# Moving the first pair of one-hot lookups of the next chunk into the current chunk, with matching changes to the transpose schedule and the waits

A Trainium2 kernel in raw Bass, reviewed for correctness before it was run.

## The reference

~~~python
import numpy as np
import jax
import jax.numpy as jnp
def _softmax(x, axis=-1):
    return jax.nn.softmax(x, axis=axis)
def _gelu(x):
    return jax.nn.gelu(x, approximate=True)
def _silu(x):
    return jax.nn.silu(x)
def _sigmoid(x):
    return jax.nn.sigmoid(x)
def _layernorm(x, axis=-1, eps=1e-05):
    m = jnp.mean(x, axis=axis, keepdims=True)
    v = jnp.var(x, axis=axis, keepdims=True)
    return (x - m) / jnp.sqrt(v + eps)
def _scatter_add(tgt, idx, src, axis=0):
    return tgt.at[idx].add(src)
def _segment_sum(src, seg, n):
    return jax.ops.segment_sum(src, seg, n)
kernel_name = 'mk_dlrm_tower_d1_rec_r8_a581c6'
def setup_inputs(seed: int=0):
    np.random.seed(seed)
    _w = jnp.asarray
    def _rec_inputs():
        import jax
        import jax.numpy as jnp
        _tk = jax.random.key(seed)
        ids = jnp.stack([jax.random.randint(jax.random.fold_in(_tk, 200 + f), (2048,), 0, v, jnp.int32) for f, v in enumerate([1250, 125000, 12500, 1250, 1000, 1250, 1250, 12500, 1250, 1000, 1250, 1000, 1000, 12500, 1000, 1250, 1250, 12500, 12500, 1250, 1000, 1000, 1250, 12500, 12500, 1000])], axis=1)
        tbl_0 = 0.05 * jax.random.normal(jax.random.fold_in(_tk, 500 + 0), (1250, 128), jnp.float32)
        tbl_1 = 0.05 * jax.random.normal(jax.random.fold_in(_tk, 500 + 1), (125000, 128), jnp.float32)
        tbl_2 = 0.05 * jax.random.normal(jax.random.fold_in(_tk, 500 + 2), (12500, 128), jnp.float32)
        tbl_3 = 0.05 * jax.random.normal(jax.random.fold_in(_tk, 500 + 3), (1250, 128), jnp.float32)
        tbl_4 = 0.05 * jax.random.normal(jax.random.fold_in(_tk, 500 + 4), (1000, 128), jnp.float32)
        tbl_5 = 0.05 * jax.random.normal(jax.random.fold_in(_tk, 500 + 5), (1250, 128), jnp.float32)
        tbl_6 = 0.05 * jax.random.normal(jax.random.fold_in(_tk, 500 + 6), (1250, 128), jnp.float32)
        tbl_7 = 0.05 * jax.random.normal(jax.random.fold_in(_tk, 500 + 7), (12500, 128), jnp.float32)
        tbl_8 = 0.05 * jax.random.normal(jax.random.fold_in(_tk, 500 + 8), (1250, 128), jnp.float32)
        tbl_9 = 0.05 * jax.random.normal(jax.random.fold_in(_tk, 500 + 9), (1000, 128), jnp.float32)
        tbl_10 = 0.05 * jax.random.normal(jax.random.fold_in(_tk, 500 + 10), (1250, 128), jnp.float32)
        tbl_11 = 0.05 * jax.random.normal(jax.random.fold_in(_tk, 500 + 11), (1000, 128), jnp.float32)
        tbl_12 = 0.05 * jax.random.normal(jax.random.fold_in(_tk, 500 + 12), (1000, 128), jnp.float32)
        tbl_13 = 0.05 * jax.random.normal(jax.random.fold_in(_tk, 500 + 13), (12500, 128), jnp.float32)
        tbl_14 = 0.05 * jax.random.normal(jax.random.fold_in(_tk, 500 + 14), (1000, 128), jnp.float32)
        tbl_15 = 0.05 * jax.random.normal(jax.random.fold_in(_tk, 500 + 15), (1250, 128), jnp.float32)
        tbl_16 = 0.05 * jax.random.normal(jax.random.fold_in(_tk, 500 + 16), (1250, 128), jnp.float32)
        tbl_17 = 0.05 * jax.random.normal(jax.random.fold_in(_tk, 500 + 17), (12500, 128), jnp.float32)
        tbl_18 = 0.05 * jax.random.normal(jax.random.fold_in(_tk, 500 + 18), (12500, 128), jnp.float32)
        tbl_19 = 0.05 * jax.random.normal(jax.random.fold_in(_tk, 500 + 19), (1250, 128), jnp.float32)
        tbl_20 = 0.05 * jax.random.normal(jax.random.fold_in(_tk, 500 + 20), (1000, 128), jnp.float32)
        tbl_21 = 0.05 * jax.random.normal(jax.random.fold_in(_tk, 500 + 21), (1000, 128), jnp.float32)
        tbl_22 = 0.05 * jax.random.normal(jax.random.fold_in(_tk, 500 + 22), (1250, 128), jnp.float32)
        tbl_23 = 0.05 * jax.random.normal(jax.random.fold_in(_tk, 500 + 23), (12500, 128), jnp.float32)
        tbl_24 = 0.05 * jax.random.normal(jax.random.fold_in(_tk, 500 + 24), (12500, 128), jnp.float32)
        tbl_25 = 0.05 * jax.random.normal(jax.random.fold_in(_tk, 500 + 25), (1000, 128), jnp.float32)
        _rk = jax.random.fold_in(_tk, 7)
        r_dense_features = -0.000520686 + 1.00062 * jax.random.normal(jax.random.fold_in(_rk, 101), (2048, 128), jnp.float32)
        W_top1 = 0.0405887 * jax.random.normal(jax.random.fold_in(_tk, 801), (607, 512), jnp.float32)
        W_top2 = 0.0441942 * jax.random.normal(jax.random.fold_in(_tk, 802), (512, 256), jnp.float32)
        W_top3 = 0.0625 * jax.random.normal(jax.random.fold_in(_tk, 803), (256, 1), jnp.float32)
        b_top1 = jnp.zeros((512,), jnp.float32)
        b_top2 = jnp.zeros((256,), jnp.float32)
        return (r_dense_features, ids, tbl_0, tbl_1, tbl_2, tbl_3, tbl_4, tbl_5, tbl_6, tbl_7, tbl_8, tbl_9, tbl_10, tbl_11, tbl_12, tbl_13, tbl_14, tbl_15, tbl_16, tbl_17, tbl_18, tbl_19, tbl_20, tbl_21, tbl_22, tbl_23, tbl_24, tbl_25, W_top1, b_top1, W_top2, b_top2, W_top3)
    r_dense_features, ids, tbl_0, tbl_1, tbl_2, tbl_3, tbl_4, tbl_5, tbl_6, tbl_7, tbl_8, tbl_9, tbl_10, tbl_11, tbl_12, tbl_13, tbl_14, tbl_15, tbl_16, tbl_17, tbl_18, tbl_19, tbl_20, tbl_21, tbl_22, tbl_23, tbl_24, tbl_25, W_top1, b_top1, W_top2, b_top2, W_top3 = _rec_inputs()
    def _L0_rec_setup():
        import jax, jax.numpy as jnp
        import numpy as np
        F = 26
        N = F + 1
        _TRIU_I, _TRIU_J = np.triu_indices(N, k=1)
        key = jax.random.key(seed)
        k1, k2 = jax.random.split(key)
        B, D = (2048, 128)
        dense_features = jax.random.normal(k1, (B, D), dtype=jnp.float32)
        sparse_features = jax.random.normal(k2, (B, F, D), dtype=jnp.float32)
        return {'dense_features': dense_features, 'sparse_features': sparse_features}
    _L0_rec_all = _L0_rec_setup()
    _L0_rec_in = {k: v for k, v in _L0_rec_all.items() if k in ()}
    del _L0_rec_all
    return {'r_dense_features': r_dense_features, 'ids': ids, 'tbl_0': tbl_0, 'tbl_1': tbl_1, 'tbl_2': tbl_2, 'tbl_3': tbl_3, 'tbl_4': tbl_4, 'tbl_5': tbl_5, 'tbl_6': tbl_6, 'tbl_7': tbl_7, 'tbl_8': tbl_8, 'tbl_9': tbl_9, 'tbl_10': tbl_10, 'tbl_11': tbl_11, 'tbl_12': tbl_12, 'tbl_13': tbl_13, 'tbl_14': tbl_14, 'tbl_15': tbl_15, 'tbl_16': tbl_16, 'tbl_17': tbl_17, 'tbl_18': tbl_18, 'tbl_19': tbl_19, 'tbl_20': tbl_20, 'tbl_21': tbl_21, 'tbl_22': tbl_22, 'tbl_23': tbl_23, 'tbl_24': tbl_24, 'tbl_25': tbl_25, 'W_top1': W_top1, 'b_top1': b_top1, 'W_top2': W_top2, 'b_top2': b_top2, 'W_top3': W_top3}
def reference(r_dense_features, ids, tbl_0, tbl_1, tbl_2, tbl_3, tbl_4, tbl_5, tbl_6, tbl_7, tbl_8, tbl_9, tbl_10, tbl_11, tbl_12, tbl_13, tbl_14, tbl_15, tbl_16, tbl_17, tbl_18, tbl_19, tbl_20, tbl_21, tbl_22, tbl_23, tbl_24, tbl_25, W_top1, b_top1, W_top2, b_top2, W_top3):
    import jax
    import jax.numpy as jnp
    def _L0_rec_ref(dense_features, sparse_features):
        import jax, jax.numpy as jnp
        import numpy as np
        F = 26
        N = F + 1
        _TRIU_I, _TRIU_J = np.triu_indices(N, k=1)
        combined = jnp.concatenate([dense_features[:, None, :], sparse_features], axis=1)
        interactions = jnp.einsum('bnd,bmd->bnm', combined, combined)
        interactions_flat = interactions[:, _TRIU_I, _TRIU_J]
        return jnp.concatenate([dense_features, interactions_flat], axis=1)
    e = jnp.stack([tbl_0[ids[:, 0]], tbl_1[ids[:, 1]], tbl_2[ids[:, 2]], tbl_3[ids[:, 3]], tbl_4[ids[:, 4]], tbl_5[ids[:, 5]], tbl_6[ids[:, 6]], tbl_7[ids[:, 7]], tbl_8[ids[:, 8]], tbl_9[ids[:, 9]], tbl_10[ids[:, 10]], tbl_11[ids[:, 11]], tbl_12[ids[:, 12]], tbl_13[ids[:, 13]], tbl_14[ids[:, 14]], tbl_15[ids[:, 15]], tbl_16[ids[:, 16]], tbl_17[ids[:, 17]], tbl_18[ids[:, 18]], tbl_19[ids[:, 19]], tbl_20[ids[:, 20]], tbl_21[ids[:, 21]], tbl_22[ids[:, 22]], tbl_23[ids[:, 23]], tbl_24[ids[:, 24]], tbl_25[ids[:, 25]]], axis=1)
    z = _L0_rec_ref(r_dense_features, e)
    z = z.reshape(z.shape[0], -1)
    h = jnp.concatenate([z, r_dense_features], axis=1)
    h = jnp.maximum(h @ W_top1 + b_top1, 0.0)
    h = jnp.maximum(h @ W_top2 + b_top2, 0.0)
    y = h @ W_top3
    return y
_drawn_inputs = setup_inputs
def setup_inputs(seed=0):
    import zlib
    import numpy as np
    out = dict(_drawn_inputs(seed))
    spreads = {'b_top1': (0.0, 0.1), 'b_top2': (0.0, 0.1)}
    factors = {}
    for name, (base, spread) in spreads.items():
        noise = np.random.default_rng([zlib.crc32(name.encode()), seed]).standard_normal(out[name].shape)
        drawn = base * np.exp(spread * noise) if base else spread * noise
        out[name] = jnp.asarray(drawn.astype(out[name].dtype))
    for name, factor in factors.items():
        out[name] = (out[name] * factor).astype(out[name].dtype)
    return out
~~~

## The kernel before

This version passed the check below.

~~~python
from contextlib import ExitStack
import concourse.bass as bass
from concourse import mybir
BATCH, DIM = 2048, 128
ROWS = (1250, 125000, 12500, 1250, 1000, 1250, 1250, 12500, 1250, 1000, 1250, 1000, 1000, 12500, 1000, 1250,
        1250, 12500, 12500, 1250, 1000, 1000, 1250, 12500, 12500, 1000)
FIELDS = len(ROWS)
SHORT = 1000
GATHERED = [f for f in range(FIELDS) if ROWS[f] != SHORT]
ONE_HOT = [f for f in range(FIELDS) if ROWS[f] == SHORT]
PARTS = 8
PART_ROWS = SHORT // PARTS
VECTORS = FIELDS + 1
TRANSPOSED = len(GATHERED)
DENSE = VECTORS - 1
PAIRS = VECTORS * (VECTORS - 1) // 2
DELTAS = VECTORS // 2
TILE = 128
TILES = 2
CHUNK = TILES * TILE
CHUNKS = BATCH // CHUNK
QUADS = 4
PRODUCT = QUADS * VECTORS
GROUPS = TILE // QUADS
CHUNK_GROUPS = CHUNK // QUADS
BANK = 512
BATCH_VECTORS = BANK // TILE
BATCHES = -(-TRANSPOSED // BATCH_VECTORS)
HOT_FIELDS = BANK // CHUNK
HOT_BATCHES = len(ONE_HOT) // HOT_FIELDS
LAYER = 5
HOT_BUFFERS = 4
BANK_GROUPS = 4
STEP_GROUPS = 2 * BANK_GROUPS
STEPS = GROUPS // STEP_GROUPS
SWING = ONE_HOT[0]
HIDDEN1, HIDDEN2 = 512, 256
PAIR_TILES = 3
PAIR_ROWS = PAIRS // PAIR_TILES
KTILES = PAIR_TILES + 1
MTILES1, MTILES2 = HIDDEN1 // 128, HIDDEN2 // 128
TILE0_AFTER = (1, 3, 4, 5, 6)
TILE0_AFTER_FIRST = (3, 4, 5, 6, 7)
IN_LAYERS = ((), (), (), (0,), (1,))
IN_PRODUCTS = ((2,), (3,), (4,), ())
IN_LAST_PRODUCTS = ((0,), (1, 2), (3, 4), ())
IN_FIRST_PRODUCTS = ((0,), (1,), (2,), (3, 4))
WRAP = VECTORS + DELTAS - 1
SLOT = QUADS * CHUNK_GROUPS
SLOTS = VECTORS * WRAP + (VECTORS + 1) * (VECTORS - 1) + 1
FIRST_SLOT = VECTORS * (WRAP - DELTAS)
def batch_vectors(b, swing):
    return range(b * BATCH_VECTORS, min((b + 1) * BATCH_VECTORS, TRANSPOSED + swing))
def build(nc, dense, ids, ids_of_field, tables, w1, b1, w2, b2, w3, out):
    fp32, fp32r, int32 = mybir.dt.float32, mybir.dt.float32r, mybir.dt.int32
    ALU, ACT = mybir.AluOpType, mybir.ActivationFunctionType
    scratch = nc.dram_tensor("scratch", (SLOTS, QUADS, CHUNK_GROUPS), fp32, kind="Internal").ap()
    with ExitStack() as ctx:
        def sb(name, shape, dt=fp32):
            return ctx.enter_context(nc.sbuf_tensor(name, shape, dt))
        def ps(name, shape):
            return ctx.enter_context(nc.psum_tensor(name, shape, fp32))
        def sem(name):
            return ctx.enter_context(nc.semaphore(name))
        identity = sb("identity", [128, 128])
        ones = sb("ones", [128, 1])
        row_of_int = sb("row_of_int", [128, 1], int32)
        row_of = sb("row_of", [128, 1])
        ids_sb = sb("ids_sb", [TILE, BATCH // TILE, FIELDS], int32)
        index = [sb(f"index{t}", [TILE, FIELDS], int32) for t in range(TILES)]
        hot_ids = sb("hot_ids", [128, len(ONE_HOT), CHUNK], int32)
        one_hot = sb("one_hot", [PART_ROWS, HOT_BUFFERS, PARTS, CHUNK], fp32r)
        high = sb("high", [PART_ROWS, len(ONE_HOT), PARTS, DIM], fp32r)
        low = sb("low", [PART_ROWS, len(ONE_HOT), PARTS, DIM], fp32r)
        rows = [sb(f"rows{t}", [TILE, TRANSPOSED + 1, DIM]) for t in range(TILES)]
        vectors = sb("vectors", [DIM, CHUNK, VECTORS])
        products = sb("products", [128, PRODUCT, CHUNK_GROUPS])
        dense_sb = sb("dense_sb", [DIM, CHUNK])
        features = sb("features", [128, KTILES, CHUNK])
        w1_sb = sb("w1_sb", [128, KTILES, HIDDEN1])
        w2_sb = sb("w2_sb", [128, MTILES1, HIDDEN2])
        w3_sb = sb("w3_sb", [128, MTILES2])
        b1_sb = sb("b1_sb", [128, MTILES1])
        b2_sb = sb("b2_sb", [128, MTILES2])
        hidden1 = sb("hidden1", [128, MTILES1, CHUNK])
        hidden2 = sb("hidden2", [128, MTILES2, CHUNK])
        weighted = sb("weighted", [128, CHUNK])
        y_sb = sb("y_sb", [1, CHUNK])
        part_columns = DIM // CHUNK_GROUPS
        stage = [products[:, h * PARTS * part_columns:(h + 1) * PARTS * part_columns, :]
                 .rearrange("p (k a) g -> p k (a g)", k=PARTS) for h in range(PRODUCT // (PARTS * part_columns))]
        stage += [x[:, :, :].rearrange("p k (h d) -> p (k h) d", d=DIM) for x in (features, hidden1)]
        assert len(stage) == len(ONE_HOT)
        w1_again = hidden2[:, :, :].rearrange("p m n -> p (m n)")
        moved = ps("moved", [128, 2, BANK])
        gram = ps("gram", [128, 2, 2, BANK])
        mlp = ps("mlp", [128, 2, 2, CHUNK])
        ids_loaded = [sem(f"ids_loaded{n}") for n in range(2)]
        hot_ids_loaded = [sem(f"hot_ids_loaded{n}") for n in range(2)]
        dense_loaded = sem("dense_loaded")
        table_loaded = [sem(f"table_loaded{n}") for n in range(len(ONE_HOT))]
        weights_loaded = sem("weights_loaded")
        constants_made = sem("constants_made")
        index_ready = [sem(f"index_ready{t}") for t in range(TILES)]
        rows_loaded = [[sem(f"rows_loaded{t}_{b}") for b in range(BATCHES)] for t in range(TILES)]
        swing_loaded = [sem(f"swing_loaded{t}") for t in range(TILES)]
        high_made = sem("high_made")
        low_made = sem("low_made")
        rows_numbered = sem("rows_numbered")
        hot_ids_shifted = sem("hot_ids_shifted")
        weights_summed = sem("weights_summed")
        dense_kept = sem("dense_kept")
        one_hot_made = sem("one_hot_made")
        batch_ready = sem("batch_ready")
        batch_kept = sem("batch_kept")
        hot_ready = sem("hot_ready")
        hot_kept = sem("hot_kept")
        step_ready = sem("step_ready")
        step_kept = sem("step_kept")
        scratch_written = sem("scratch_written")
        pairs_loaded = sem("pairs_loaded")
        layer_ready = sem("layer_ready")
        layer_kept = sem("layer_kept")
        half_weighted = sem("half_weighted")
        weighted_made = sem("weighted_made")
        out_written = sem("out_written")
        CHUNK_BATCHES = TILES * BATCHES
        CHUNK_STEPS = TILES * STEPS
        assert CHUNK_BATCHES % 2 == CHUNK_STEPS % 2 == HOT_BATCHES % 2 == 0
        SCRATCH_DMAS = 2 * QUADS
        WEIGHTS = 7
        CONSTANTS = 4
        HOT_ID_FIELDS = slice(0, HOT_FIELDS), slice(HOT_FIELDS, len(ONE_HOT))
        assert TRANSPOSED % BATCH_VECTORS and CHUNKS % 2 == 0
        def chunks(engine, chunk):
            chunk(0, True, False, False)
            with engine.Fori(0, CHUNKS // 2 - 1) as pair:
                c = engine.snap(pair * 2 + 1)
                chunk(c, False, False, False)
                c = engine.snap(pair * 2 + 2)
                chunk(c, False, False, True)
            chunk(CHUNKS - 1, False, True, False)
        block = ctx.enter_context(nc.Block())
        @block.sync
        def _(sp):
            def load_dense(c):
                sp.dma_start(dense_sb[:, :], dense[bass.ds(c * DIM, DIM), :]).then_inc(dense_loaded, 16)
            def load_table(n):
                sp.dma_start(stage[n][0:PART_ROWS, :, :],
                             tables[ONE_HOT[n]].rearrange("(p k) d -> p k d", k=PARTS))\
                    .then_inc(table_loaded[n], 16)
            def load_hot_ids(c, n):
                fields = HOT_ID_FIELDS[n]
                width = (fields.stop - fields.start) * CHUNK
                sp.dma_start(hot_ids[:, fields, :].rearrange("p f s -> p (f s)"),
                             ids_of_field[bass.ds(c, 1), fields.start * CHUNK:fields.stop * CHUNK]
                             .broadcast_to([128, width])).then_inc(hot_ids_loaded[n], 16)
            def store_y(at):
                sp.dma_start(out[bass.ds(at, CHUNK), :].rearrange("b o -> o b"), y_sb[:, :]).then_inc(out_written, 16)
            for n, tiles in enumerate((slice(0, TILES), slice(TILES, BATCH // TILE))):
                sp.dma_start(ids_sb[:, tiles, :],
                             ids[tiles.start * TILE:tiles.stop * TILE, :].rearrange("(t p) f -> p t f", p=TILE))\
                    .then_inc(ids_loaded[n], 16)
                if n == 0:
                    load_hot_ids(0, 0)
                    load_table(0)
                    load_hot_ids(0, 1)
                    load_table(1)
            sp.sem_inc(out_written, 16)
            for n in range(2, len(ONE_HOT)):
                load_table(n)
            load_dense(0)
            sp.wait_ge(low_made, HOT_BUFFERS + 1)
            for into, source in (
                (w1_sb[0:PAIR_ROWS, 0:PAIR_TILES, :], w1[0:PAIRS, :].rearrange("(k p) n -> p k n", p=PAIR_ROWS)),
                (w1_sb[:, PAIR_TILES, :], w1[PAIRS:PAIRS + DIM, :]),
                (w1_again, w1[PAIRS + DIM:PAIRS + 2 * DIM, :]),
                (w2_sb[:, :, :], w2.rearrange("(k p) n -> p k n", p=128)),
                (w3_sb[:, :], w3),
                (b1_sb[:, :], b1),
                (b2_sb[:, :], b2),
            ):
                sp.dma_start(into, source).then_inc(weights_loaded, 16)
            def chunk(c, first, last, swing):
                if not last:
                    following = c + 1 if first else sp.snap(c + 1)
                    sp.wait_ge(batch_ready, c * CHUNK_BATCHES + (BATCHES + 1))
                    for n in range(2):
                        load_hot_ids(following, n)
                if not (first or last):
                    at = sp.snap(c * CHUNK - CHUNK)
                    sp.wait_ge(layer_kept, c * LAYER)
                    store_y(at)
                if not last:
                    following = c + 1 if first else sp.snap(c + 1)
                    sp.wait_ge(dense_kept, c + 1)
                    load_dense(following)
                if not first:
                    sp.wait_ge(pairs_loaded, c * 16)
                sp.wait_ge(step_kept, c * CHUNK_STEPS + (2 + CHUNK_STEPS))
                for q in range(QUADS):
                    block_row, block_column = VECTORS * q, VECTORS * (QUADS - 1 - q)
                    for rows_, columns, slot in (
                        ((0, VECTORS - 1), (0, VECTORS - 1), VECTORS * (WRAP - VECTORS + 1)),
                        ((DELTAS + 1, VECTORS), (VECTORS - DELTAS, VECTORS), (VECTORS + 1) * (DELTAS + 1)),
                    ):
                        height, width = rows_[1] - rows_[0], columns[1] - columns[0]
                        into = bass.AP(scratch.tensor, slot * SLOT + q * CHUNK_GROUPS,
                                       [[(VECTORS + 1) * SLOT, height], [VECTORS * SLOT, width], [1, CHUNK_GROUPS]])
                        sp.dma_start(into, products[block_row + rows_[0]:block_row + rows_[1],
                                                    block_column + columns[0]:block_column + columns[1], :])\
                            .then_inc(scratch_written, 16)
                if last:
                    sp.wait_ge(layer_ready, c * LAYER + (2 - LAYER))
                sp.wait_ge(scratch_written, c * (16 * SCRATCH_DMAS) + 16 * SCRATCH_DMAS)
                sp.dma_start(features[0:PAIR_ROWS, 0:PAIR_TILES, :],
                             scratch[FIRST_SLOT:FIRST_SLOT + PAIRS, :, :]
                             .rearrange("(k p) q g -> p k (q g)", p=PAIR_ROWS)).then_inc(pairs_loaded, 16)
            chunks(sp, chunk)
            for c in (CHUNKS - 2, CHUNKS - 1):
                sp.wait_ge(layer_kept, LAYER * (c + 1))
                store_y(c * CHUNK)
            sp.wait_ge(out_written, 16 * (CHUNKS + 1))
        @block.gpsimd
        def _(pool):
            nc.gpsimd.memset(identity[:, :], 0.0).then_inc(constants_made, 1)
            nc.gpsimd.iota(row_of_int[:, :], pattern=[[1, 1]], base=0, channel_multiplier=PARTS)\
                .then_inc(constants_made, 1)
            nc.gpsimd.memset(ones[:, :], 1.0).then_inc(constants_made, 1)
            pool.wait_ge(constants_made, CONSTANTS - 1)
            nc.gpsimd.affine_select(out=identity[:, :], in_=identity[:, :], compare_op=ALU.not_equal, fill=1.0,
                                    base=0, pattern=[[-1, 128]], channel_multiplier=1).then_inc(constants_made, 1)
            def gather(t, b, swing):
                for v in batch_vectors(b, swing):
                    f = (GATHERED + [SWING])[v]
                    pool.indirect_dma_start(
                        rows[t][:, v, :], None, tables[f][:, :],
                        bass.IndirectOffsetOnAxis(ap=index[t][:, f:f + 1], axis=0),
                    ).then_inc(swing_loaded[t] if f == SWING else rows_loaded[t][b], 16)
            for t in range(TILES):
                pool.wait_ge(index_ready[t], 1)
                for b in range(BATCHES):
                    gather(t, b, False)
            batches = pool.alloc_register("batches")
            pool.reg_mov(batches, 1)
            def chunk(c, last, swing):
                for t in range(TILES):
                    for b in range(BATCHES):
                        count = (c - 1) * CHUNK_BATCHES + t * BATCHES + b + 1 if last else pool.snap(batches)
                        if b == 0:
                            pool.wait_ge(index_ready[t], c + 1)
                        pool.wait_ge(batch_ready, count)
                        if not last:
                            pool.reg_add(batches, batches, 1)
                        gather(t, b, swing)
            with pool.Fori(0, CHUNKS // 2 - 1) as pair:
                c = pool.snap(pair * 2 + 1)
                chunk(c, False, False)
                c = pool.snap(pair * 2 + 2)
                chunk(c, False, True)
            chunk(CHUNKS - 1, True, False)
        @block.tensor
        def _(pe):
            def transpose_batch(c, t, b, swing):
                n = t * BATCHES + b
                batch = batch_vectors(b, swing)
                gathers = len(batch_vectors(b, False))
                pe.wait_ge(rows_loaded[t][b], c * (16 * gathers) + 16 * gathers)
                if len(batch) > gathers:
                    pe.wait_ge(swing_loaded[t], c * 8)
                pe.wait_ge(batch_kept, c * CHUNK_BATCHES + (n + 1))
                for m, v in enumerate(batch):
                    last = nc.tensor.transpose(moved[:, n % 2, m * TILE:(m + 1) * TILE], rows[t][:, v, :],
                                               identity[:, :])
                last.then_inc(batch_ready, 1)
            def multiply(c, t, between=lambda s: None):
                pe.wait_ge(batch_kept, c * CHUNK_BATCHES + (2 + (t + 1) * BATCHES))
                if t == 0:
                    pe.wait_ge(hot_kept, c * HOT_BATCHES + (2 + HOT_BATCHES))
                for s in range(STEPS):
                    n = t * STEPS + s
                    pe.wait_ge(step_kept, c * CHUNK_STEPS + (n + 1))
                    for g in range(STEP_GROUPS):
                        at = t * TILE + (s * STEP_GROUPS + g) * QUADS
                        bank, col = divmod(g, BANK_GROUPS)
                        four = vectors[:, at:at + QUADS, :].rearrange("d s v -> d (s v)")
                        last = nc.tensor.matmul(gram[0:PRODUCT, n % 2, bank, col * PRODUCT:(col + 1) * PRODUCT],
                                                four, four, start=True, stop=True)
                    last.then_inc(step_ready, 1)
                    between(s)
            def look_up(c, h, first_chunk, swing):
                j, m = divmod(h, HOT_FIELDS)
                if first_chunk:
                    pe.wait_ge(high_made, h + 1)
                if m == 0 or h == swing:
                    pe.wait_ge(hot_kept, c * HOT_BATCHES + (j + 1))
                pe.wait_ge(one_hot_made, c * len(ONE_HOT) + (h + 1))
                for part in (high, low):
                    if first_chunk and part is low:
                        pe.wait_ge(low_made, h + 1)
                    for k in range(PARTS):
                        last = nc.tensor.matmul(mlp[:, j % 2, m, :], part[:, h, k, :],
                                                one_hot[:, h % HOT_BUFFERS, k, :],
                                                start=(part is high and k == 0),
                                                stop=(part is low and k == PARTS - 1))
                if m == HOT_FIELDS - 1:
                    last.then_inc(hot_ready, 1)
            def layers(c, between, lookups):
                pe.wait_ge(pairs_loaded, c * 16 + 16)
                pe.wait_ge(dense_kept, c + 1)
                if lookups is None:
                    pe.wait_ge(layer_kept, c * LAYER)
                for m in range(MTILES1):
                    if m % 2 == 0 and lookups is not None:
                        pe.wait_ge(hot_kept, lookups * HOT_BATCHES + (2 + HOT_BATCHES - 1 + m // 2))
                    for k in range(KTILES):
                        height = PAIR_ROWS if k < PAIR_TILES else DIM
                        last = nc.tensor.matmul(mlp[:, m // 2, m % 2, :],
                                                w1_sb[0:height, k, m * 128:(m + 1) * 128],
                                                features[0:height, k, :], start=(k == 0), stop=(k == KTILES - 1))
                    if m % 2:
                        last.then_inc(layer_ready, 1)
                    between(m)
                for m in range(MTILES2):
                    for k in range(MTILES1):
                        if m == 0 and k % 2 == 0:
                            pe.wait_ge(layer_kept, c * LAYER + (1 + k // 2))
                        last = nc.tensor.matmul(mlp[:, m, 0, :], w2_sb[:, k, m * 128:(m + 1) * 128],
                                                hidden1[:, k, :], start=(k == 0), stop=(k == MTILES1 - 1))
                    last.then_inc(layer_ready, 1)
                between(4)
            def last_layer(c):
                pe.wait_ge(weighted_made, c + 1)
                nc.tensor.matmul(mlp[0:1, 1, 1, :], ones[:, :], weighted[:, :], start=True, stop=True)\
                    .then_inc(layer_ready, 1)
            def chunk(c, first, last, swing):
                after = TILE0_AFTER_FIRST if first else TILE0_AFTER
                for h in range(swing, len(ONE_HOT)):
                    look_up(c, h, first, swing)
                    if h in after:
                        transpose_batch(c, 0, after.index(h), swing)
                if not (first or last):
                    layers(c - 1, lambda n: [transpose_batch(c, 1, b, swing) for b in IN_LAYERS[n]], c)
                in_products = IN_FIRST_PRODUCTS if first else IN_LAST_PRODUCTS if last else IN_PRODUCTS
                multiply(c, 0, lambda s: [transpose_batch(c, 1, b, swing) for b in in_products[s]])
                if not (first or last):
                    last_layer(c - 1)
                multiply(c, 1)
                if first:
                    pe.wait_ge(weights_summed, 1)
                if last:
                    layers(c - 1, lambda n: None, None)
                    last_layer(c - 1)
            pe.wait_ge(constants_made, CONSTANTS)
            chunks(pe, chunk)
            layers(CHUNKS - 1, lambda n: None, None)
            last_layer(CHUNKS - 1)
        @block.vector
        def _(dve):
            def ready_index(tile, t):
                nc.vector.tensor_copy(index[t][:, :], ids_sb[:, tile, :]).then_inc(index_ready[t], 1)
            def shift_hot_ids(fields):
                nc.vector.tensor_scalar(hot_ids[:, fields, :], hot_ids[:, fields, :], row_of[:, 0:1], None,
                                        ALU.subtract).then_inc(hot_ids_shifted, 1)
            def make_one_hots(h, swing=False):
                skipped = int(swing and h == 0)
                buffer = h % HOT_BUFFERS
                for k in range(PARTS):
                    last = nc.vector.tensor_scalar(one_hot[:, buffer + skipped:buffer + HOT_FIELDS, k, :],
                                                   hot_ids[0:PART_ROWS, h + skipped:h + HOT_FIELDS, :], float(k), None,
                                                   ALU.is_equal)
                last.then_inc(one_hot_made, HOT_FIELDS)
            def keep_lookups(c, first, swing, and_then):
                made = HOT_BUFFERS
                for j in range(HOT_BATCHES):
                    if j == HOT_BATCHES - 1:
                        and_then()
                    dve.wait_ge(hot_ready, c * HOT_BATCHES + (j + 1))
                    v = TRANSPOSED + j * HOT_FIELDS
                    skipped = int(swing and j == 0)
                    nc.vector.tensor_copy(vectors[:, :, v + skipped:v + HOT_FIELDS].rearrange("d s v -> d v s"),
                                          mlp[:, j % 2, skipped:HOT_FIELDS, :]).then_inc(hot_kept, 1)
                    if made < len(ONE_HOT):
                        make_one_hots(made)
                        for h in range(made, made + HOT_FIELDS):
                            if first:
                                split(h)
                        made += HOT_FIELDS
                    if j == 0:
                        dve.wait_ge(dense_loaded, c * 16 + 16)
                        nc.vector.tensor_copy(vectors[:, :, DENSE], dense_sb[:, :])
            def split(h):
                dve.wait_ge(high_made, h + 1)
                nc.vector.tensor_tensor(low[:, h, :, :], stage[h][0:PART_ROWS, :, :],
                                        high[:, h, :, :].bitcast(fp32), ALU.subtract).then_inc(low_made, 1)
            def weigh(c):
                dve.wait_ge(layer_kept, c * LAYER + 3)
                nc.vector.tensor_scalar(weighted[:, :], hidden2[:, 0, :], w3_sb[:, 0:1], None, ALU.mult)\
                    .then_inc(half_weighted, 1)
                dve.wait_ge(half_weighted, c + 1)
                dve.wait_ge(layer_kept, c * LAYER + 4)
                nc.vector.scalar_tensor_tensor(weighted[:, :], hidden2[:, 1, :], w3_sb[:, 1:2], weighted[:, :],
                                               ALU.mult, ALU.add).then_inc(weighted_made, 1)
            dve.sem_inc(hot_kept, 2)
            dve.wait_ge(ids_loaded[0], 16)
            for t in range(TILES):
                ready_index(t, t)
            dve.wait_ge(constants_made, CONSTANTS)
            nc.vector.tensor_copy(row_of[:, :], row_of_int[:, :]).then_inc(rows_numbered, 1)
            dve.wait_ge(rows_numbered, 1)
            for h in range(0, HOT_BUFFERS, HOT_FIELDS):
                n = h // HOT_FIELDS
                dve.wait_ge(hot_ids_loaded[n], 16)
                shift_hot_ids(HOT_ID_FIELDS[n])
                dve.wait_ge(hot_ids_shifted, n + 1)
                make_one_hots(h)
                split(h)
                split(h + 1)
            def chunk(c, first, last, swing):
                tile = c * TILES + TILES
                if not first:
                    tile = dve.snap(tile)
                def next_index(t):
                    if not last:
                        dve.wait_ge(batch_ready, c * CHUNK_BATCHES + (t + 1) * BATCHES)
                        if first and t == 0:
                            dve.wait_ge(ids_loaded[1], 16)
                        ready_index(bass.ds(tile + t, 1), t)
                keep_lookups(c, first, swing, lambda: next_index(0))
                if first:
                    dve.wait_ge(weights_loaded, 16 * WEIGHTS)
                    nc.vector.tensor_tensor(w1_sb[:, PAIR_TILES, :], w1_sb[:, PAIR_TILES, :], w1_again[:, :],
                                            ALU.add).then_inc(weights_summed, 1)
                if not (first or last):
                    weigh(c - 1)
                if not last:
                    for n in range(2):
                        dve.wait_ge(hot_ids_loaded[n], c * 16 + 32)
                    shift_hot_ids(slice(0, len(ONE_HOT)))
                    dve.wait_ge(hot_ids_shifted, c + 3)
                    for h in range(0, HOT_BUFFERS, HOT_FIELDS):
                        make_one_hots(h, swing=not (first or swing))
                next_index(1)
                if not first:
                    dve.wait_ge(layer_ready, c * LAYER + (2 - LAYER))
                nc.vector.tensor_copy(features[:, PAIR_TILES, :].rearrange("d (q g) -> d q g", q=QUADS),
                                      dense_sb[:, :].rearrange("d (g q) -> d q g", q=QUADS)).then_inc(dense_kept, 1)
            chunks(dve, chunk)
            for c in (CHUNKS - 2, CHUNKS - 1):
                weigh(c)
        @block.scalar
        def _(act):
            act.sem_inc(batch_kept, 2)
            act.sem_inc(step_kept, 2)
            def keep_batch(c, t, b, swing):
                n = t * BATCHES + b
                batch = batch_vectors(b, swing)
                act.wait_ge(batch_ready, c * CHUNK_BATCHES + (n + 1))
                nc.scalar.activation(
                    vectors[:, t * TILE:(t + 1) * TILE, batch[0]:batch[-1] + 1].rearrange("d s v -> d v s"),
                    moved[:, n % 2, 0:len(batch) * TILE].rearrange("d (v s) -> d v s", s=TILE), ACT.Copy)\
                    .then_inc(batch_kept, 1)
            def keep_products(c, t, between=lambda s: None):
                for s in range(STEPS):
                    n = t * STEPS + s
                    first = t * GROUPS + s * STEP_GROUPS
                    act.wait_ge(step_ready, c * CHUNK_STEPS + (n + 1))
                    nc.scalar.activation(
                        products[0:PRODUCT, ::-1, first:first + STEP_GROUPS].rearrange("p x (b g) -> p b g x", b=2),
                        gram[0:PRODUCT, n % 2, :, 0:BANK_GROUPS * PRODUCT]
                        .rearrange("p b (g x) -> p b g x", g=BANK_GROUPS), ACT.Copy).then_inc(step_kept, 1)
                    between(s)
            def keep_layers(c, between=lambda n: None):
                between(0)
                for half in range(2):
                    act.wait_ge(layer_ready, c * LAYER + (half + 1))
                    for m in range(2 * half, 2 * half + 2):
                        last = nc.scalar.activation(hidden1[:, m, :], mlp[:, half, m % 2, :], ACT.Relu,
                                                    bias=b1_sb[:, m:m + 1])
                    last.then_inc(layer_kept, 1)
                    if half == 0:
                        between(1)
                        between(2)
                between(3)
                for m in range(MTILES2):
                    act.wait_ge(layer_ready, c * LAYER + (3 + m))
                    nc.scalar.activation(hidden2[:, m, :], mlp[:, m, 0, :], ACT.Relu, bias=b2_sb[:, m:m + 1])\
                        .then_inc(layer_kept, 1)
                between(4)
            def keep_y(c):
                act.wait_ge(layer_ready, c * LAYER + 5)
                act.wait_ge(out_written, c * 16 + 16)
                nc.scalar.activation(
                    y_sb[:, :].rearrange("o (g q) -> o q g", q=QUADS),
                    mlp[0:1, 1, 1, :].rearrange("o (q g) -> o q g", q=QUADS), ACT.Copy).then_inc(layer_kept, 1)
            def chunk(c, first, last, swing):
                for b in range(BATCHES):
                    keep_batch(c, 0, b, swing)
                if not (first or last):
                    keep_layers(c - 1, lambda n: [keep_batch(c, 1, b, swing) for b in IN_LAYERS[n]])
                if not first:
                    act.wait_ge(scratch_written, c * (16 * SCRATCH_DMAS))
                in_products = IN_FIRST_PRODUCTS if first else IN_LAST_PRODUCTS if last else IN_PRODUCTS
                keep_products(c, 0, lambda s: [keep_batch(c, 1, b, swing) for b in in_products[s]])
                if not (first or last):
                    keep_y(c - 1)
                keep_products(c, 1)
                if first:
                    act.wait_ge(weights_loaded, 16 * WEIGHTS)
                if last:
                    keep_layers(c - 1)
                    keep_y(c - 1)
            for h in range(len(ONE_HOT)):
                act.wait_ge(table_loaded[h], 16)
                nc.scalar.activation(high[:, h, :, :], stage[h][0:PART_ROWS, :, :], ACT.Copy).then_inc(high_made, 1)
            chunks(act, chunk)
            keep_layers(CHUNKS - 1)
            keep_y(CHUNKS - 1)
def _w1_order():
    at = {}
    for a in range(VECTORS):
        for b in range(a + 1, VECTORS):
            at[a, b] = DIM + len(at)
    reference = [f + 1 for f in GATHERED + ONE_HOT] + [0]
    order = []
    for delta in range(DELTAS, 0, -1):
        for i in range(VECTORS):
            a, b = reference[i], reference[(i + delta) % VECTORS]
            order.append(at[min(a, b), max(a, b)])
    return order + list(range(DIM)) + list(range(DIM + PAIRS, DIM + PAIRS + DIM))
def kernel(**inputs):
    import numpy as _np
    import concourse.bacc as _bacc
    from concourse import mybir as _mybir
    from concourse.bass_utils import run_bass_kernel_spmd as _run
    nc = _bacc.Bacc("TRN2", target_bir_lowering=False, num_devices=1)
    arrays = {}
    def declare(name, a):
        arrays[f"in_{name}_dram"] = _np.ascontiguousarray(a)
        return nc.dram_tensor(f"in_{name}_dram", a.shape, _mybir.dt.from_np(a.dtype), kind="ExternalInput").ap()
    def chunk_by_chunk(a):
        return a.reshape(CHUNKS, CHUNK, -1).transpose(0, 2, 1)
    dense = declare("dense", chunk_by_chunk(_np.asarray(inputs["r_dense_features"])).reshape(CHUNKS * DIM, CHUNK))
    ids = declare("ids", inputs["ids"])
    ids_of_field = declare("ids_of_field",
                           chunk_by_chunk(_np.asarray(inputs["ids"])[:, ONE_HOT]).reshape(CHUNKS, -1))
    tables = [declare(f"tbl_{f}", inputs[f"tbl_{f}"]) for f in range(FIELDS)]
    w1 = declare("w1", _np.asarray(inputs["W_top1"])[_w1_order()])
    def columns(name):
        return declare(name, _np.asarray(inputs[name]).reshape(-1, 128).T)
    rest = [columns("b_top1"), declare("W_top2", inputs["W_top2"]), columns("b_top2"), columns("W_top3")]
    out = nc.dram_tensor("out_0_dram", (BATCH, 1), _mybir.dt.float32, kind="ExternalOutput").ap()
    build(nc, dense, ids, ids_of_field, tables, w1, *rest, out)
    r = _run(nc, [arrays], core_ids=[0])
    return r.results[0]["out_0_dram"]
~~~

## The change

The tensor engine used to start each chunk with all the one-hot lookups, after the last Gram products of the previous chunk. The new schedule issues the first lookup pair (fields 0 and 1) of chunk c+1 between the two Gram halves of chunk c, so that the vector engine can evacuate it as soon as the second half ends. To support this, the hot ids are fetched one transpose batch earlier and the vector engine waits explicitly for the previous chunk's products before it overwrites `vectors`. In the first chunk the tile-1 transposes are spread over five slots around the product steps, in the last chunk over four.

~~~diff
--- before.py
+++ after.py
@@ -38,14 +38,16 @@
 PAIR_TILES = 3
 PAIR_ROWS = PAIRS // PAIR_TILES
 KTILES = PAIR_TILES + 1
 MTILES1, MTILES2 = HIDDEN1 // 128, HIDDEN2 // 128
-TILE0_AFTER = (1, 3, 4, 5, 6)
+EARLY = HOT_FIELDS
+TILE0_AFTER = (2, 3, 4, 5, 6)
 TILE0_AFTER_FIRST = (3, 4, 5, 6, 7)
 IN_LAYERS = ((), (), (), (0,), (1,))
-IN_PRODUCTS = ((2,), (3,), (4,), ())
-IN_LAST_PRODUCTS = ((0,), (1, 2), (3, 4), ())
-IN_FIRST_PRODUCTS = ((0,), (1,), (2,), (3, 4))
+IN_PRODUCTS = ((), (2,), (3,), (4,), ())
+IN_LAST_PRODUCTS = ((0,), (1,), (2,), (3, 4), ())
+IN_FIRST_PRODUCTS = ((0,), (1,), (2,), (3,), ())
+LATE_FIRST = 4
 WRAP = VECTORS + DELTAS - 1
 SLOT = QUADS * CHUNK_GROUPS
 SLOTS = VECTORS * WRAP + (VECTORS + 1) * (VECTORS - 1) + 1
 FIRST_SLOT = VECTORS * (WRAP - DELTAS)
@@ -183,9 +185,9 @@
                 sp.dma_start(into, source).then_inc(weights_loaded, 16)
             def chunk(c, first, last, swing):
                 if not last:
                     following = c + 1 if first else sp.snap(c + 1)
-                    sp.wait_ge(batch_ready, c * CHUNK_BATCHES + (BATCHES + 1))
+                    sp.wait_ge(batch_ready, c * CHUNK_BATCHES + BATCHES)
                     for n in range(2):
                         load_hot_ids(following, n)
                 if not (first or last):
                     at = sp.snap(c * CHUNK - CHUNK)
@@ -273,8 +275,9 @@
                     last = nc.tensor.transpose(moved[:, n % 2, m * TILE:(m + 1) * TILE], rows[t][:, v, :],
                                                identity[:, :])
                 last.then_inc(batch_ready, 1)
             def multiply(c, t, between=lambda s: None):
+                between(0)
                 pe.wait_ge(batch_kept, c * CHUNK_BATCHES + (2 + (t + 1) * BATCHES))
                 if t == 0:
                     pe.wait_ge(hot_kept, c * HOT_BATCHES + (2 + HOT_BATCHES))
                 for s in range(STEPS):
@@ -286,9 +289,9 @@
                         four = vectors[:, at:at + QUADS, :].rearrange("d s v -> d (s v)")
                         last = nc.tensor.matmul(gram[0:PRODUCT, n % 2, bank, col * PRODUCT:(col + 1) * PRODUCT],
                                                 four, four, start=True, stop=True)
                     last.then_inc(step_ready, 1)
-                    between(s)
+                    between(s + 1)
             def look_up(c, h, first_chunk, swing):
                 j, m = divmod(h, HOT_FIELDS)
                 if first_chunk:
                     pe.wait_ge(high_made, h + 1)
@@ -334,9 +337,9 @@
                 nc.tensor.matmul(mlp[0:1, 1, 1, :], ones[:, :], weighted[:, :], start=True, stop=True)\
                     .then_inc(layer_ready, 1)
             def chunk(c, first, last, swing):
                 after = TILE0_AFTER_FIRST if first else TILE0_AFTER
-                for h in range(swing, len(ONE_HOT)):
+                for h in range(0 if first else EARLY, len(ONE_HOT)):
                     look_up(c, h, first, swing)
                     if h in after:
                         transpose_batch(c, 0, after.index(h), swing)
                 if not (first or last):
@@ -344,8 +347,14 @@
                 in_products = IN_FIRST_PRODUCTS if first else IN_LAST_PRODUCTS if last else IN_PRODUCTS
                 multiply(c, 0, lambda s: [transpose_batch(c, 1, b, swing) for b in in_products[s]])
                 if not (first or last):
                     last_layer(c - 1)
+                if not last:
+                    following_swing = not (first or swing)
+                    for h in range(following_swing, EARLY):
+                        look_up(c + 1, h, False, following_swing)
+                if first:
+                    transpose_batch(c, 1, LATE_FIRST, swing)
                 multiply(c, 1)
                 if first:
                     pe.wait_ge(weights_summed, 1)
                 if last:
@@ -374,8 +383,10 @@
                 made = HOT_BUFFERS
                 for j in range(HOT_BATCHES):
                     if j == HOT_BATCHES - 1:
                         and_then()
+                    if j == 0 and not first:
+                        dve.wait_ge(step_ready, c * CHUNK_STEPS)
                     dve.wait_ge(hot_ready, c * HOT_BATCHES + (j + 1))
                     v = TRANSPOSED + j * HOT_FIELDS
                     skipped = int(swing and j == 0)
                     nc.vector.tensor_copy(vectors[:, :, v + skipped:v + HOT_FIELDS].rearrange("d s v -> d v s"),
@@ -460,17 +471,18 @@
                     vectors[:, t * TILE:(t + 1) * TILE, batch[0]:batch[-1] + 1].rearrange("d s v -> d v s"),
                     moved[:, n % 2, 0:len(batch) * TILE].rearrange("d (v s) -> d v s", s=TILE), ACT.Copy)\
                     .then_inc(batch_kept, 1)
             def keep_products(c, t, between=lambda s: None):
+                between(0)
                 for s in range(STEPS):
                     n = t * STEPS + s
                     first = t * GROUPS + s * STEP_GROUPS
                     act.wait_ge(step_ready, c * CHUNK_STEPS + (n + 1))
                     nc.scalar.activation(
                         products[0:PRODUCT, ::-1, first:first + STEP_GROUPS].rearrange("p x (b g) -> p b g x", b=2),
                         gram[0:PRODUCT, n % 2, :, 0:BANK_GROUPS * PRODUCT]
                         .rearrange("p b (g x) -> p b g x", g=BANK_GROUPS), ACT.Copy).then_inc(step_kept, 1)
-                    between(s)
+                    between(s + 1)
             def keep_layers(c, between=lambda n: None):
                 between(0)
                 for half in range(2):
                     act.wait_ge(layer_ready, c * LAYER + (half + 1))
@@ -501,8 +513,10 @@
                 if not first:
                     act.wait_ge(scratch_written, c * (16 * SCRATCH_DMAS))
                 in_products = IN_FIRST_PRODUCTS if first else IN_LAST_PRODUCTS if last else IN_PRODUCTS
                 keep_products(c, 0, lambda s: [keep_batch(c, 1, b, swing) for b in in_products[s]])
+                if first:
+                    keep_batch(c, 1, LATE_FIRST, swing)
                 if not (first or last):
                     keep_y(c - 1)
                 keep_products(c, 1)
                 if first:
~~~

## The check

The check is the build for the chip, then a run in the instruction-level simulator with its race detector on. The run must end, and the outputs must be finite and agree with the reference within bounds. The ways it can end:

A. it passes
B. a data race: two accesses to the same memory (SBUF, PSUM or DRAM) that nothing orders, a PSUM bank conflict among them
C. a semaphore race: a wait that different increments can meet, or an increment or clear that is not ordered with a wait and can change what the wait sees
D. deadlock or hang: instructions wait on each other for ever, whether the build finds the cycle, the simulator stops, or the run times out
E. NaN or inf turns up in an output or on the way
F. wrong values: finite, but they differ from the reference by more than the check allows
G. a read of memory that was never written or still holds another tile's data, or an access out of bounds
H. the build refuses the kernel: no space, an operand or instruction that the hardware rules do not allow, or a check of the builder such as low-precision accumulation
I. the chip stops the program with an error

## The review, before the run

Constants: 8 chunks, 5 transpose batches per tile (`CHUNK_BATCHES` 10), 4 steps per tile (`CHUNK_STEPS` 8), 4 hot batches, `EARLY` 2.

**`vectors`, the riskiest buffer.** `multiply(c, 1)` reads all 27 columns, and `hot_ready` for pair 0 of chunk c+1 now fires before it. The old implicit ordering is gone. The new `dve.wait_ge(step_ready, c * CHUNK_STEPS)` replaces it: in chunk c it needs 8c, which is every step of chunks 0 to c-1. It stands before the j=0 copy, and the DENSE copy and later pairs follow in DVE order. Scalar-engine writes still follow transposes issued after `multiply(c, 1)`.

**PSUM `mlp` bank 0.** The early pair has j=0, so it writes bank 0.
- The previous lookup there is j=2 of chunk c. `hot_kept >= 4(c+1)+1`, with the initial 2, needs 4c+3 kept batches, which includes it.
- The last layer output there is `mlp[:, 0, 0, :]` of `layers(c-1)`. `last_layer(c-1)` waits for `weighted_made`, and `weigh` waits for `layer_kept` +3 and +4, so the Scalar read is finished.
- `keep_y(c-1)` reads bank 1, which the early pair does not touch. Bank 1 is next written by h=2 of chunk c+1. By then `multiply(c, 1)` s=2 has waited `step_kept >= 8c+7`, met only by a Scalar step after `keep_y`.
- h=4 of chunk c+1 reuses bank 0 after `hot_kept >= 4(c+1)+3`, so the early pair has been kept.

**`one_hot` buffers.** Buffers 0 and 1 for chunk c+1 are made after all four `hot_ready` waits of chunk c. They are rewritten by `make_one_hots(4)` only after the early pair's `hot_ready`.

**`hot_ids`, with the wait lowered to +5.** The fifth tile-0 transpose follows h=6, or h=7 in chunk 0. h=6 waits `one_hot_made >= 8c+7`. Increments are by 2, so this is met only at 8c+8, when the last reader of `hot_ids` has finished.

**Swing parity.** `following_swing = not (first or swing)` is the same expression that DVE passes to `make_one_hots`. It is False after chunk 0, True after odd chunks and False after even ones. For a swing chunk only h=1 is issued, and `h == swing` keeps its bank wait. `hot_ready` still rises once per pair, in order.

**Deadlock.** The early lookups in chunk c need DVE to pass `weigh(c-1)` and the hot-id load.
- `weigh(c-1)` needs the layers that PE issued earlier in chunk c.
- The load needs `batch_ready` 10c+5, also issued earlier, and SP finishing chunk c-1, which depends only on chunk c-1 work and `keep_y(c-2)`.
- `next_index(1)` comes after the one-hots. In chunk 0 it waits for batch 4 of tile 1, which PE issues right after the early lookups without DVE's help.
- DVE's `step_ready` wait in chunk c+1 needs only work PE can finish.

**Transpose schedule.** First chunk, on PE and Scalar alike: n=5, s0, n=6, s1, n=7, s2, n=8, s3, n=9, then the second half. n=9 waits `batch_kept >= 10`, that is n=7 kept, which is earlier in Scalar's list. Last chunk: n=5, s0, n=6, s1, n=7, s2, n=8 and 9, s3, again on both. Middle chunks keep their old order, because the empty first entry cancels the shift of `between`. All tables have five entries. `TILE0_AFTER` now starts at 2, matching the loop start.

**Other reuse.** `weighted` is read by `last_layer(c-1)` before the early `hot_ready`, and `weigh(c)` runs after it. `hidden2`, `features`, `rows` and `index` keep their old chains. The unwritten `mlp` half in swing chunks is still skipped by the copy.

**Build and numerics.** No new memory or operand shapes appear. `c + 1` is an expression of the same kind as the existing `c - 1`. Each accumulation group stays contiguous with its own start flag, and the arithmetic is unchanged.

The place that deserves the least trust is the early `look_up(c + 1, ...)` block together with DVE's j=0 copy, since two old implicit orderings vanish there. Both are replaced.

A 89%, B 4%, C 1%, D 3%, E 0.5%, F 1%, G 0.5%, H 0.5%, I 0.5%

Forecast: A

## The result

The version passed the check.

## Which parts matter

Each of these was run through the same check:

- the change without its part at lines 187 to 277 (from `sp.wait_ge(batch_ready, c * CHUNK_BATCHES + (BATCHES + 1))`) of the kernel before: deadlocked ("DeadlockException: Deadlock detected! / simulate(): machine quiescent with 12 timeline(s) still parked — deadlock: /   core 0 I-1073: parked on SemWait { wait: SyncWait { sync_type: semaphore, id: 137, ant_name: Some("batch_kept"), wait_mode: sem_ge_imm, wait_value: Some(12), wait_reg: None }, receive_overhead_ns: 12 }")
- the change without its part at lines 378 to 464 (from `dve.wait_ge(hot_ready, c * HOT_BATCHES + (j + 1))`) of the kernel before: deadlocked ("DeadlockException: Deadlock detected! / simulate(): machine quiescent with 18 timeline(s) still parked — deadlock: /   core 0 I-1079: parked on SemWait { wait: SyncWait { sync_type: semaphore, id: 137, ant_name: Some("batch_kept"), wait_mode: sem_ge_imm, wait_value: Some(12), wait_reg: None }, receive_overhead_ns: 12 }")

## Why

The run passed with the race detector on. What follows is what orders the riskiest places.

**Transpose batches in chunk 0.** PE and Scalar must walk one list of batches. Both now call `between(0)` before the steps, and both handle `LATE_FIRST` after the first half. PE issues n=5, s0, n=6, s1, n=7, s2, n=8, s3, n=9, and Scalar keeps the same order. The second half waits `pe.wait_ge(batch_kept, c * CHUNK_BATCHES + (2 + (t + 1) * BATCHES))`, which is 12 in chunk 0: 2 initial plus 10 kept.

The two runs with a part left out each lack one side's `between(0)`, and both parked on `batch_kept` with `wait_value: Some(12)`.

- Without the PE call, batch 0 of tile 1 is never transposed, so `batch_ready` stops at 9. Scalar's last wait in this list, in `keep_batch(c, 1, LATE_FIRST, swing)`, needs 10. PE sits later in its own code, at the head of `multiply(c, 1)`, with `batch_kept` at 2 + 9 = 11. The next transposes stand behind that wait.
- Without the Scalar call, PE issues all 10 transposes but Scalar keeps only 9, so `batch_kept` is again 11. Scalar has gone on to the second `keep_products` and waits for `step_ready` 5. That step lies behind PE's wait for 12.

**`vectors`.** The early pair lets `hot_ready` for chunk c+1 rise before `multiply(c, 1)` has read all columns. In chunk c, `dve.wait_ge(step_ready, c * CHUNK_STEPS)` holds the j=0 copy until all 8c earlier steps are done. The DENSE copy and the later pairs follow in DVE order. By the code, without this line the copy could overwrite columns 18 and 19 while PE still reads them. The second run did drop this line, but PE parked at the head of `multiply(0, 1)`. By the code DVE could go on to the unguarded j=0 copy of chunk 1, but the reads that the line protects were never issued. Dropping the guard alone was not run.

**`mlp` bank 0.** The early pair waits `hot_kept` 4(c+1)+1, which with 2 initial means pairs 0 to 2 of chunk c are kept. `last_layer(c - 1)` precedes it on PE and waits for `weighted_made`. DVE raises that only after `layer_kept` shows that Scalar has finished reading `mlp[:, 0, 0, :]`. `keep_y` reads bank 1. The early pair's `one_hot_made` wait gives the same ordering a second time, because DVE makes those one-hots after `weigh(c - 1)`.

**Swing field.** `following_swing = not (first or swing)` matches DVE's `swing=not (first or swing)`. The early pair starts at h=1 for chunks 2, 4 and 6. If PE started at h=0 where DVE skipped it, the lookup would use a `one_hot` buffer that was not remade (not run).

**`hot_ids`.** The SP wait is now 10c+5. The fifth transpose follows h=6, or h=7 in chunk 0. h=6 needs `one_hot_made` 8c+7, reached only at 8c+8, after DVE's last read for that chunk.

**What is not settled.** The first omission also put the SP wait back to 10c+6. By the code that value still arrives before the early lookups once `between(0)` is present, so the deadlock does not show that the lower wait is needed. No run isolates the SP line, the `step_ready` guard, `LATE_FIRST` or `TILE0_AFTER`.

## On a chip

No chip run is shown. The "PSUM — Partial Sum Buffer" page of the Trainium skill says that engines colliding on a bank and quadrant end with an error status and damaged data, so on a chip the `mlp` sharing rests on the semaphore chain in the code. Nothing shown says whether the earlier lookups save time.

## The review in hindsight

The forecast was right. One deciding step was the transpose trace: "First chunk, on PE and Scalar alike: n=5, s0, n=6, s1, n=7, s2, n=8, s3, n=9, then the second half." Both runs with a part left out fail exactly because one engine loses n=5 from that list. The other was finding that the implicit ordering on `vectors` was gone and that `step_ready` at 8c replaces it.

One thin spot: the review compared the order of the two lists but did not work out the total of 12 that `multiply(c, 1)` needs in chunk 0. That total is where an unpaired batch shows up. The place it trusted least, the early lookups with DVE's j=0 copy, was not tested alone by any run.

## What to carry to other kernels

When a callback schedule shared by two engines gains a slot or shifts by one, list the items each engine handles per trip and compare both the order and the total with the next wait on their semaphore. One unpaired call left the total at 11 against a wait of 12, and it deadlocked whichever engine lacked the call. When a run omits several edits together, trace which one caused the stop: a deadlock that comes before the accesses a guard protects says nothing about that guard.
